# A change to a kernel

A Trainium2 kernel in raw Bass. Each change is traced through the code before it is run; then its result is given, and at the end why.

## The inputs

The reference program's inputs, by name, type and shape:

~~~text
x: float32 [384, 1024]
src: int32 [6528]
dst: int32 [6528]
edge_type_5: int32 [6528]
L0_gnn_edge_type_weights: float32 [4]
L0_gnn_wq: float32 [1024, 1024]
L0_gnn_bq: float32 [1024]
L0_gnn_wk: float32 [1024, 1024]
L0_gnn_bk: float32 [1024]
L0_gnn_wv: float32 [1024, 1024]
L0_gnn_bv: float32 [1024]
L0_gnn_wiq: float32 [1024, 1024]
L0_gnn_biq: float32 [1024]
L0_gnn_wik: float32 [1024, 1024]
L0_gnn_bik: float32 [1024]
L0_gnn_wiv: float32 [1024, 1024]
L0_gnn_biv: float32 [1024]
L0_gnn_wo: float32 [1024, 1024]
L0_gnn_bo: float32 [1024]
L0_ffn_clip_x: float32 [1]
L0_ffn_clip_down: float32 [1]
L0_ffn_w_gate: float32 [352, 1024]
L0_ffn_w_up: float32 [352, 1024]
L0_ffn_w_down: float32 [1024, 352]
~~~

## The kernel

This version passes the check below. Parts that the changes do not touch are left out, as marked.

~~~python
from contextlib import ExitStack
import concourse.bass as bass
from concourse import mybir
F32 = mybir.dt.float32
F32R = mybir.dt.float32r
BF16 = mybir.dt.bfloat16
F16 = mybir.dt.float16
I32 = mybir.dt.int32
ALU = mybir.AluOpType
ACT = mybir.ActivationFunctionType
X_AXIS = mybir.AxisListType.X
AXES = (X_AXIS, mybir.AxisListType.XY)
P = 128
N = 384
NT = N // P
C = 1024
KT = C // P
D = 64
# ... lines 19 to 25 stand in the diff
I_TILES = [(0, P), (P, P), (2 * P, I_F - 2 * P)]
IT = len(I_TILES)
RING = 4
STAGE = 2
PIECES = [slice(q * C // 4, (q + 1) * C // 4) for q in range(4)]
CV, CIV, CQ, CK, CPAIR, CO = 0, 8, 16, 24, 32, 48
CHUNKS = 56
BACK = 30
AHEAD = 2
MAGIC = 1.5 * 2.0 ** 23
HALF = 1536.0
HALF_BITS = 0x6600
NO_EDGE = -1e30
QMAX = 127.0
LN_EPS = 1e-5
# ... lines 41 to 47 stand in the diff
        def sem(name):
            return ctx.enter_context(nc.semaphore(name))
        X = sb("X", [P, NT, C], F32)
        XT = [sb(f"XT{i}", [P, KT, N], F32R) for i in range(2)]
        AT = [sb(f"AT{i}", [P, KT, N], F32R) for i in range(2)]
        QT = [sb(f"QT{i}", [P, KT, N], F32R) for i in range(2)]
        V2 = sb("V2", [P, NT, C], F32)
        stage = sb("stage", [P, STAGE, C], F32)
        ring = [sb(f"ring{i}", [P, RING, C], F32R) for i in range(2)]
        scratch = sb("scratch", [P, 3 * NT * N], F32)
# ... lines 58 to 61 left out
        VA = [sb(f"VA{h}", [P, NT, P], F32R) for h in range(2)]
        guT = sb("guT", [P, KT, 2 * I_F], BF16)
        wdT = sb("wdT", [P, IT, C], BF16)
        ident = sb("ident", [P, P], F32)
        wide = sb("wide", [P, 5 * P], BF16)
        tri = sb("tri", [P, P], BF16)
        place = sb("place", [P, EC], I32)
# ... lines 69 to 78 stand in the diff
        ecol = sb("ecol", [P, 8, EC], F32)
        dup = sb("dup", [P, EC], F32)
        diag = sb("diag", [P, P], F32)
        ew = sb("ew", [P, 8, 4], F32)
        clip = sb("clip", [P, 4, 2], F32)
        stats = sb("stats", [P, NT, 2, 6], F32)
        mv = sb("mv", [P, NT, 2], F32)
# ... lines 86 to 89 left out
        dsc = sb("dsc", [P, KT], F32)
        gmx = sb("gmx", [P, 13], F32)
        nmean = sb("nmean", [P, NT], F32)
        PS = ctx.enter_context(nc.psum_tensor("PS", [P, 8, HC], F32))
        PROJ, TPOSE, OUT = 0, 2, 1
        def score_bank(p, h, m):
            return 2 + h * NT + m if p < 7 else 2 + (2 * m + h) % 4
# ... lines 97 to 109 stand in the diff
        at = KT * N // 2
        xqT = scratch[:, 0:at].bitcast(BF16).rearrange("p (k n) -> p k n", k=KT)
        hq = scratch[:, at:at + IT * N // 2].bitcast(BF16).rearrange("p (i n) -> p i n", i=IT)
        at += IT * N // 2
        units = [area.rearrange("p (k n) -> p k n", k=4)
                 for area in [V2[:, u // 2, u % 2 * HC:(u % 2 + 1) * HC] for u in range(4)]
                 + [stage[:, 1, u * HC:(u + 1) * HC] for u in range(2)]]
        sig, hid = V2[:, :, 0:N], V2[:, :, HC:HC + N]
        down_t = [sig[:, j, :] for j in range(NT)] + [stage[:, :, :].rearrange("p s c -> p (s c)")[:, j * N:(j + 1) * N]
                                                      for j in range(KT - NT)]
        blank = scratch[:, 3 * C:3 * C + N].rearrange("p (a n) -> p a n", a=1)
        gu_ps = PS[:, 2, :].bitcast(F16).rearrange("p (k i) -> p k i", k=KT)
        dn_ps = PS[:, 3, :].bitcast(F16)[:, 0:IT * P].rearrange("p (i o) -> p i o", i=IT)
        WO, GATE, UP, DOWN, RED = ((0, 6), (7, 4), (5, 2)), (2, 5, 1), (0, 7, 3), ((6, 2, 5, 1), (4, 0, 7, 3)), (5, 4)
        TURNED = ((1, 0, 7), (3, 6, 4))
        def wo_chunk(c):
            if c < RING:
                return [ring[i][:, c, :] for i in range(2)]
            area, at_c = (QT, (c - RING) * C) if c < 7 else (AT, 0)
            return [area[i][:, :, :].rearrange("p k n -> p (k n)")[:, at_c:at_c + C] for i in range(2)]
        def turned(hf, m):
            return PS[:, TURNED[hf][m], :].rearrange("p (k n) -> p k n", k=4)
# ... lines 132 to 136 left out
        edges_in = sem("edges_in")
        small_in = sem("small_in")
        bc_in = sem("bc_in")
        bo_added = sem("bo_added")
        consts = sem("consts")
# ... lines 142 to 150 left out
        proj_low = sem("proj_low")
        acc_free = sem("acc_free")
        rows_ready = sem("rows_ready")
        cols_ready = sem("cols_ready")
        blank_ready = sem("blank_ready")
        codes_blank = [sem(f"codes_blank{b}") for b in range(LISTS)]
        place_ready = sem("place_ready")
# ... lines 158 to 164 stand in the diff
        ffn_q = sem("ffn_q")
        ffn_full = sem("ffn_full")
        ffn_evac = sem("ffn_evac")
        s_full = [sem(f"s_full{h}") for h in range(2)]
        s_seen = sem("s_seen")
        s_free = sem("s_free")
# ... lines 171 to 202 left out
        class Chain:
            def __init__(self, eng, s):
                self.eng, self.sem, self.n = eng, s, 0
            def link(self, ins):
                ins.then_inc(self.sem, 1)
                self.n = self.n + 1
            def join(self):
                self.eng.wait_ge(self.sem, self.n)
            def step(self, ins):
                self.link(ins)
                self.join()
        block = ctx.enter_context(nc.Block())
        @block.sync
        def _(sp):
            def load(c, slot):
                sp.dma_start(stage[:, slot, :], weights[bass.ds(c, 1), :, :].rearrange("c p n -> p (c n)")
                             ).then_inc(stage_in[slot], 16)
            def load_ffn(s, turned):
                if turned:
                    sp.wait_ge(ffn_full, turned)
                i, j = s // 4, s % 4
                buf = FFN_BUF[s]
                if j < IT:
                    sp.dma_start(gu_in[buf], w_gate_up[IT * i + j:IT * i + j + 1, :, :].rearrange(
                        "s p (b n) -> p (s b) n", b=2)).then_inc(ffn_in[buf], 16)
                sp.dma_start(dn_in[buf], w_down[s:s + 1, :, :].rearrange("s p n -> p (s n)")
                             ).then_inc(ffn_in[buf], 16)
            for t in range(NT):
                sp.dma_start(X[:, t, :], x[t * P:(t + 1) * P, :]).then_inc(x_in[t], 16)
            for c in range(STAGE):
                load(c, c)
            def chunks(first, last):
                with sp.Fori(first // 2, last // 2) as i:
                    for j in range(2):
                        sp.wait_ge(w_low, 2 * i + (j - 1))
                        load(2 * i + j, j)
# ... lines 239 to 257 stand in the diff
            load_ffn(4, 2)
            next_chunk(11)
# ... lines 260 to 266 stand in the diff
                next_chunk(c)
            chunks(18, CHUNKS)
            for q in range(KT // 2):
                cs = slice(2 * q * P, 2 * (q + 1) * P)
                sp.wait_ge(y_out, 2 * q + 2)
                sp.dma_start(out.rearrange("(m p) c -> p m c", p=P)[:, :, cs], X[:, :, cs]).then_inc(out_done, 16)
            sp.wait_ge(out_done, 16 * (KT // 2))
        @block.gpsimd
        def _(pool):
            pool.memset(ident[:, :], 0.0).then_inc(consts, 1)
            pool.memset(wide[:, :], 0.0).then_inc(consts, 1)
            pool.memset(tri[:, :], 1.0).then_inc(consts, 1)
            pool.memset(ones[:, :], 1.0).then_inc(consts, 1)
            for w in range(4):
                ins = pool.memset(kinds[:, w:w + 1], float(w))
            ins.then_inc(consts, 1)
            pool.wait_ge(consts, 5)
            pool.affine_select(out=ident[:, :], in_=ident[:, :], compare_op=ALU.not_equal, fill=1.0,
                               base=0, pattern=[[-1, P]], channel_multiplier=1).then_inc(consts, 1)
            pool.affine_select(out=wide[:, 2 * P:3 * P], in_=wide[:, 2 * P:3 * P], compare_op=ALU.not_equal,
                               fill=1.0, base=0, pattern=[[-1, P]], channel_multiplier=1).then_inc(consts, 1)
            pool.affine_select(out=tri[:, :], in_=tri[:, :], compare_op=ALU.is_ge,
                               fill=0.0, base=-1, pattern=[[1, P]], channel_multiplier=-1).then_inc(consts, 1)
            pool.memset(minus[:, :], -HALF)
# ... lines 291 to 309 stand in the diff
            chain.link(pool.tensor_scalar(ecol[:, KEY, :], ecol[:, SRC, :], float(N), None, ALU.mult))
            chain.step(pool.tensor_scalar(ecol[:, NEG, :], ecol[:, TYP, :], 0.0, 4.0, ALU.is_lt, ALU.mult))
            chain.link(pool.tensor_tensor(ecol[:, KEY, :], ecol[:, KEY, :], ecol[:, DST, :], ALU.add))
            chain.step(pool.tensor_tensor(ecol[:, TYP, :], ecol[:, TYP, :], ecol[:, NEG, :], ALU.add))
            chain.step(pool.tensor_scalar(ecol[:, TYP, :], ecol[:, TYP, :], 0.25, 1.0, ALU.mult, ALU.add))
            for b in range(LISTS):
                part_b = slice(b * PER_LIST, (b + 1) * PER_LIST)
                ins = pool.tensor_scalar(ecol[:, VAL, part_b], ecol[:, TYP, part_b], 16.0 ** (b + 1), 0.0,
                                         ALU.mult, ALU.add)
            ins.then_inc(cols_ready, 1)
            def low(c, slot):
                pool.wait_ge(w_high, c + 1)
                for piece in PIECES:
                    ins = pool.tensor_tensor(ring[1][:, slot, piece], stage[:, slot % STAGE, piece],
# ... lines 324 to 328 left out
            for i in range(PER_LIST):
                for b in range(LISTS):
# ... lines 331 to 335 left out
                    pool.indirect_dma_start(codes[b].rearrange("(n a) -> n a", a=1),
                                            bass.IndirectOffsetOnAxis(ap=place[:, t:t + 1], axis=0),
                                            ecol[:, VAL, t:t + 1], None, bounds_check=N * N - 1, oob_is_err=False
                                            ).then_inc(scattered[b], 16)
            pool.wait_ge(bo_added, 2 * NT)
            pool.wait_ge(ffn_full, 8)
            for b, area in enumerate((SM[0], SM[1], mask)):
                pool.wait_ge(scattered[b], 16 * PER_LIST)
                pool.dma_start(area, codes[b].rearrange("(m p n) -> p m n", m=NT, p=P)).then_inc(code_back, 16)
# ... lines 345 to 351 left out
            def pair_v(u):
                for h, r in enumerate(ROWS):
                    if u:
                        pool.wait_ge(o_full, 2 * u + h - 1)
                    pool.tensor_copy(VA[h][:, :, r], V2[:, :, u * P + h * D:u * P + h * D + D]).then_inc(vp_high, 1)
                    pool.wait_ge(vp_high, 2 * u + h + 1)
                    pool.sem_inc(vp_seen, 1)
                    pool.tensor_tensor(VA[h][:, :, ROWS[1 - h]], V2[:, :, u * P + h * D:u * P + h * D + D],
# ... lines 360 to 369 left out
            low(51, 3)
            spare_low(52)
            pair_v(7)
            for c in range(53, CHUNKS):
                spare_low(c)
        @block.scalar
# ... lines 376 to 388 stand in the diff
                act.wait_ge(w_used, c + 1)
                act.activation(ring[0][:, slot, :], stage[:, slot % STAGE, :], ACT.Copy).then_inc(w_high, 1)
            def spare_high(c):
                act.wait_ge(stage_in[c % STAGE], 16 * (c // 2 + 1))
                act.wait_ge(w_used, RING + (CO if c == CHUNKS - 1 else CO - 1))
                act.activation(wo_chunk(c - CO)[0], stage[:, c % STAGE, :], ACT.Copy).then_inc(w_high, 1)
            def t_take(tau, bank, dst):
                act.wait_ge(t_full, tau + 1)
                act.activation(dst, PS[:, bank, 0:N], ACT.Copy).then_inc(t_high, 1)
            for m in range(NT):
                act.wait_ge(var_ready, m + 1)
# ... lines 400 to 408 stand in the diff
                with act.Fori(0, 2) as i:
                    for j in range(4):
                        high(2 * i + ((chunk0 + AHEAD + j) // 2), 4 * i + (chunk0 + AHEAD + j), (j + AHEAD) % RING)
                        act.wait_ge(w_used, 4 * i + (RING + chunk0 + j + 1))
                        act.activation(dst[0][:, bass.ds(4 * i + j, 1), :].rearrange("p k n -> p (k n)"),
                                       PS[:, PROJ + j % 2, 0:N], ACT.Identity,
                                       bias=bias[:, bass.ds(4 * i + (bias0 + j), 1)]).then_inc(proj_high, 1)
            act.wait_ge(small_in, 3 * 16)
            def ffn_take(s):
                i, j = s // 4, s % 4
                act.wait_ge(ffn_full, s + 1)
# ... lines 420 to 422 left out
                                   bias=minus[:, 0:1])
                cs, last = slice(s * P, (s + 1) * P), I_TILES[2][1]
                act.activation(wdT[:, 0:2, cs], dn_ps[:, 0:2, :], ACT.Identity, bias=minus[:, 0:1])
                act.activation(wdT[0:last, 2, cs], dn_ps[0:last, 2, :], ACT.Identity, bias=minus[0:last, 0:1]
                               ).then_inc(ffn_evac, 1)
            for s in range(8):
# ... lines 429 to 434 stand in the diff
            for s in range(8):
                high((s + CIV + AHEAD) // 2, s + CIV + AHEAD, (s + AHEAD) % RING)
# ... lines 437 to 443 stand in the diff
                        else:
                            act.wait_ge(w_used, RING + CIV + s + 1)
                        act.activation(V2[:, m, s // 4 * HC:(s // 4 + 1) * HC], PS[:, INNER_V[s // 4][m], :], ACT.Copy
                                       ).then_inc(acc_free, 1)
            chain.step(act.activation(ew[:, 1, :], ew[:, 0, :], ACT.Abs))
            chain.step(act.activation(ew[:, 2, :], ew[:, 1, :], ACT.Exp, scale=-1.0))
# ... lines 450 to 453 left out
            def q_high(t):
                act.wait_ge(w_used, 2 * t + (RING + CPAIR + 1))
                act.activation(Q2[t % 2][0][:, :], PS[:, PROJ, 0:N], ACT.Identity,
                               bias=bias[:, BIAS_IQ + t:BIAS_IQ + t + 1]).then_inc(proj_high, 1)
            def k_high(t):
                act.wait_ge(w_used, 2 * t + (RING + CPAIR + 2))
                act.activation(K2[0][:, :], PS[:, PROJ + (t < 2), 0:N], ACT.Identity,
                               bias=bias[:, BIAS_IK + t:BIAS_IK + t + 1]).then_inc(proj_high, 1)
            def exps(p, h):
                act.wait_ge(greatest_in, 2 * p + h + 1)
                for m in range(NT):
                    ins = act.activation(SM[h][:, m, :], SM[h][:, m, :], ACT.Exp, scale=-1.0,
                                         bias=smx[:, 0, h * NT + m:h * NT + m + 1],
                                         accum_out=smx[:, 2, h * NT + m:h * NT + m + 1])
                ins.then_inc(exp_done, 1)
            def o_take(u, h):
                r = slice(h * D, h * D + D)
                act.wait_ge(o_full, 2 * u + h + 1)
                act.activation(XT[0][r, u, :], PS[r, OUT, 0:N], ACT.Identity,
# ... lines 473 to 525 left out
            chain.step(act.activation(rs[:, 4, :], kinds[:, 0:NT], ACT.Sqrt))
            for m in range(NT):
                act.wait_ge(var_ready, NT + m + 1)
                act.activation(rs[:, 1, m:m + 1], rs[:, 0, m:m + 1], ACT.Sqrt).then_inc(root_ready, 1)
                if m < NT - 1:
                    act.activation(V2[:, m, :], X[:, m, :], ACT.Identity, bias=nmean[:, m:m + 1]).then_inc(centred, 1)
                    act.wait_ge(centred, m + 1)
                    act.wait_ge(red_t, m + 1)
                    act.activation(V2[:, m, :], V2[:, m, :], ACT.Copy, scale=rs[:, 2, m:m + 1]).then_inc(y_scaled, 1)
            chain.step(act.activation(rs[:, 4, :], kinds[:, 0:NT], ACT.Silu))
# ... lines 536 to 542 left out
            for i, (_, iw) in enumerate(I_TILES):
                act.wait_ge(gu_full, 2 * i + 1)
                act.activation(sig[0:iw, i, :], PS[0:iw, GATE[i], 0:N], ACT.Silu,
# ... lines 546 to 548 left out
                act.activation(hid[0:iw, i, :], hid[0:iw, i, :], ACT.Copy,
                               scale=gmx[0:iw, 12:13]).then_inc(ht_ready, 1)
            act.wait_ge(dsc_ready, 1)
            for j in range(KT):
                act.wait_ge(d_full, j + 1)
                act.activation(down_t[j], PS[:, DOWN[0][j % 4], 0:N], ACT.Copy, scale=dsc[:, j:j + 1]).then_inc(d_scaled, 1)
# ... lines 555 to 561 stand in the diff
                              start=True, stop=True)
            spare_columns = slice(N, HC)
            keep_clock(48, spare_columns)
            for m in range(NT):
                pe.wait_ge(y_ready, m + 1)
                for k in range(KT):
                    ins = pe.transpose(PS[:, k, m * P:(m + 1) * P], V2[:, m, k * P:(k + 1) * P], ident[:, :])
# ... lines 569 to 572 left out
            def passes(outs, lhs, rhs, start, stop):
                for n, (a, b) in enumerate(((0, 0), (0, 1), (1, 0))):
                    ins = pe.matmul(outs, lhs[a], rhs[b], start=start and n == 0, stop=stop and n == 2,
                                    skip_group_check=True)
# ... lines 577 to 581 left out
            def part(slot, bank, src, ks, turned=False):
                w = [ring[i][:, slot, :].rearrange("p (k o) -> p k o", k=KT) for i in range(2)]
                for k in ks:
                    if turned:
                        pe.wait_ge(t_low, k + 3)
                    ins = passes(PS[:, PROJ + bank, 0:N], [w[i][:, k, :] for i in range(2)],
# ... lines 588 to 594 left out
            def ffn_turn(s):
                pe.wait_ge(ffn_q, s + 1)
                if s:
                    pe.wait_ge(ffn_evac, s)
                buf = FFN_BUF[s]
                if s % 4 < IT:
                    iw = I_TILES[s % 4][1]
                    for k in range(KT):
                        pe.transpose(gu_ps[:, k, 0:iw], gu_half[buf][0:iw, k // 4, k % 4 * P:(k % 4 + 1) * P],
                                     turner[0:iw, 0:iw])
# ... lines 605 to 627 stand in the diff
                i, j = c // 4, c % 4
                pe.wait_ge(w_low, CIV + c + 1)
                if i == 0:
# ... lines 631 to 638 stand in the diff
                        k = 2 * j + k2
                        ins = passes(PS[:, INNER_V[i][m], :], [AT[s][:, k, m * P:(m + 1) * P] for s in range(2)],
                                     [w[s][:, k2, :] for s in range(2)], k == 0, k == KT - 1)
                    if j == 3 and m < NT - 1:
                        ins.then_inc(iv_full, 1)
                finish(ins)
                if c < 6:
# ... lines 646 to 654 left out
            def score(p, tiles):
                for m in tiles:
                    for n, (a, b) in enumerate(((0, 0), (0, 1), (1, 0))):
                        for h, r in enumerate(ROWS):
                            ins = pe.matmul(PS[:, score_bank(p, h, m), 0:N], Q2[p % 2][a][r, m * P:(m + 1) * P],
# ... lines 660 to 662 left out
            def turn_probs(u, h):
                pe.wait_ge(p_ready, 2 * u + h + 1)
                for m in range(NT):
                    if u == 7 and (h, m) > (1, 0):
                        pe.wait_ge(t_low, 2 + KT + 6 * u + m)
                    for n in range(NT):
                        ins = pe.transpose(PS[:, turn_bank(u, h, m), n * P:(n + 1) * P],
                                           SM[h][:, n, m * P:(m + 1) * P], ident[:, :])
                    ins.then_inc(t_full, 1)
            def weigh(u, h):
# ... lines 673 to 676 left out
                for m in range(NT):
                    for s in range(2):
                        ins = pe.matmul(PS[:, OUT, 0:N], VA[h][:, m, :], PT[h][s][:, m, :],
# ... lines 680 to 712 left out
            def output(m, hf, js):
                for j in js:
# ... lines 715 to 718 left out
                    for k2 in range(2):
                        k = 2 * j + k2
                        ins = passes(PS[:, WO[m][hf], :], [XT[i][:, k, m * P:(m + 1) * P] for i in range(2)],
# ... lines 722 to 756 left out
            def turn_y(m, hf):
                pe.wait_ge(y_scaled, m + 1 if m < NT - 1 else NT + hf)
                for k in range(4):
                    kc = 4 * hf + k
                    ins = pe.transpose(turned(hf, m)[:, k, :], V2[:, m, kc * P:(kc + 1) * P], ident[:, :])
                ins.then_inc(yt_full, 1)
            def spread_max(n, at_col, turns):
                pe.wait_ge(red_t, turns)
                pe.transpose(PS[:, RED[n], 0:P], gmx[:, at_col:at_col + 1].to_broadcast([P, P]), ident[:, :]
# ... lines 766 to 779 left out
            def gate_up(hf, g, i):
                i0, iw = I_TILES[i]
                for k in range(4 * hf, 4 * hf + 4):
                    ins = pe.matmul(PS[0:iw, (GATE, UP)[g][i], 0:N], guT[:, k, g * I_F + i0:g * I_F + i0 + iw],
                                    xqT[:, k, :], start=(k == 0), stop=(k == KT - 1), skip_group_check=True)
# ... lines 785 to 800 left out
            def down(j):
                if j >= 4:
                    pe.wait_ge(d_scaled, j - 3)
                for i, (_, iw) in enumerate(I_TILES):
                    if j == 0:
                        pe.wait_ge(hq_ready, i + 1)
                    ins = pe.matmul(PS[:, DOWN[0][j % 4], 0:N], wdT[0:iw, i, j * P:(j + 1) * P], hq[0:iw, i, :],
                                    start=(i == 0), stop=(i == IT - 1))
                ins.then_inc(d_full, 1)
            def turn_back(j):
# ... lines 811 to 813 left out
                for m in range(NT):
                    ins = pe.transpose(PS[:, DOWN[1][j % 4], m * P:(m + 1) * P], down_t[j][:, m * P:(m + 1) * P], ident[:, :])
# ... lines 816 to 823 left out
        def _(dve):
            chain = Chain(dve, dve_chain)
            dve.sem_inc(t_low, 2)
            dve.sem_inc(proj_low, 2)
            def moments(m):
                for g in range(2):
                    chain.link(dve.bn_stats(stats[:, m, g, :], X[:, m, g * HC:(g + 1) * HC]))
                chain.join()
                chain.step(dve.bn_aggr(mv[:, m, :], stats[:, m, :, :].rearrange("p a b -> p (a b)")))
                dve.tensor_scalar(rs[:, 0, m:m + 1], mv[:, m, 1:2], LN_EPS, None, ALU.add).then_inc(var_ready, 1)
            def norm(n, m):
                v, root, inv, two = (rs[:, c, m:m + 1] for c in range(4))
                dve.wait_ge(root_ready, NT * n + m + 1)
                chain.step(dve.reciprocal(inv, root))
                chain.step(dve.scalar_tensor_tensor(two, inv, v, root, ALU.mult, ALU.add))
                chain.step(dve.tensor_scalar(two, two, 0.5, None, ALU.mult))
                chain.step(dve.reciprocal(inv, two))
                dve.tensor_scalar(V2[:, m, :], X[:, m, :], mv[:, m, 0:1], inv,
                                  ALU.subtract, ALU.mult).then_inc(y_ready, 1)
            dve.wait_ge(consts, 6)
            dve.tensor_scalar(diag[:, :], ident[:, :], 1.75, None, ALU.mult)
# ... lines 845 to 850 left out
            def t_rest(tau, bank, high, low):
                dve.wait_ge(t_high, tau + 1)
                dve.tensor_tensor(low, PS[:, bank, 0:N], high.bitcast(F32), ALU.subtract).then_inc(t_low, 1)
            for k in range(KT):
                t_rest(k, k, XT[0][:, k, :], XT[1][:, k, :])
            SRC, DST, KEY, TYP, NEG, VAL = range(6)
            def tile_low(a, k, b, dst, col):
                dve.wait_ge(proj_high, a + 1)
                at_k = [dst[s][:, bass.ds(k, 1), :].rearrange("p k n -> p (k n)") for s in range(2)]
# ... lines 860 to 875 stand in the diff
                if j < IT:
                    chain.link(dve.tensor_reduce(fsc[:, 0, s, 0:1], gu_in[buf], AXES[1], ALU.max,
                                                 apply_absolute_value=True))
                chain.step(dve.tensor_reduce(fsc[:, 0, s, 1:2], dn_in[buf], AXES[0], ALU.max,
                                             apply_absolute_value=True))
                both = slice(0 if j < IT else 1, 2)
                chain.step(dve.tensor_scalar(fsc[:, 1, s, both], fsc[:, 0, s, both], 1.0 / QMAX, None, ALU.mult))
                chain.step(dve.reciprocal(fsc[:, 2, s, both], fsc[:, 1, s, both]))
                if j < IT:
# ... lines 885 to 891 stand in the diff
                dve.tensor_tensor(ring[1][:, c % RING, :], stage[:, c % STAGE, :], ring[0][:, c % RING, :].bitcast(F32),
# ... lines 893 to 903 stand in the diff
                if 3 < s < 7:
                    ffn_step(s - 4)
            dve.wait_ge(w_low, CIV + 2)
            for s in range(3, 8):
                low(CIV + s - 1)
                ffn_step(s)
            for c in range(CIV + 7, CIV + 10):
                low(c)
            dve.wait_ge(bc_in, 16)
            for s in range(8):
                low(CQ + 2 + s)
                if s < 2 * NT:
                    m, cs = s // 2, slice(s % 2 * HC, (s % 2 + 1) * HC)
                    dve.tensor_tensor(X[:, m, cs], X[:, m, cs], bo_bc[:, cs], ALU.add).then_inc(bo_added, 1)
                tile_low(s + 8, s, s % 2, QT, s + BIAS_Q)
            dve.wait_ge(soft_in, 2)
            chain.step(dve.scalar_tensor_tensor(ew[:, 4, :], ew[:, 0, :], 0.0, ew[:, 3, :], ALU.max, ALU.add))
            chain.step(dve.tensor_scalar(ew[:, 5, :], ew[:, 4, :], 1.0 / SCALE, None, ALU.mult))
            chain.step(dve.tensor_scalar(clip[:, 2, :], clip[:, 1, :], 1.0, None, ALU.add))
            chain.step(dve.reciprocal(clip[:, 3, :], clip[:, 2, :]))
            chain.step(dve.tensor_scalar(clip[:, 2, :], clip[:, 3, :], 1.0 / QMAX, None, ALU.mult))
# ... lines 925 to 931 left out
            chain.step(dve.tensor_tensor(mask, mask, SM[0], ALU.add))
            k_tile(4)
            chain.step(dve.tensor_tensor(mask, mask, SM[1], ALU.add))
            for m in range(NT):
                own = mask[:, m, m * P:(m + 1) * P]
                chain.link(dve.tensor_tensor(own, own, diag[:, :], ALU.add))
            chain.join()
            k_tile(5)
            kind = SM[0].bitcast(I32)
            chain.step(dve.tensor_scalar(kind, mask.bitcast(I32), 21, 3, ALU.logical_shift_right, ALU.bitwise_and))
            chain.step(dve.tensor_scalar(mask, mask, 0.0, NO_EDGE, ALU.is_equal, ALU.mult))
            k_tile(6)
            def weight_of(w):
                chain.step(dve.tensor_scalar(SM[1], kind, kinds[:, w:w + 1], ew[:, 5, w:w + 1], ALU.is_equal, ALU.mult))
                chain.step(dve.tensor_tensor(mask, mask, SM[1], ALU.add))
# ... lines 947 to 950 left out
            def q_low(t):
                dve.wait_ge(proj_high, 2 * t + 25)
                dve.scalar_tensor_tensor(Q2[t % 2][1][:, :], PS[:, PROJ, 0:N], bias[:, BIAS_IQ + t:BIAS_IQ + t + 1],
                                         Q2[t % 2][0][:, :].bitcast(F32), ALU.add, ALU.subtract).then_inc(proj_low, 1)
            def k_low(t):
                dve.wait_ge(proj_high, 2 * t + 26)
                dve.scalar_tensor_tensor(K2[1][:, :], PS[:, PROJ + (t < 2), 0:N], bias[:, BIAS_IK + t:BIAS_IK + t + 1],
                                         K2[0][:, :].bitcast(F32), ALU.add, ALU.subtract).then_inc(proj_low, 1)
            def masked(p, h, tiles):
                for m in tiles:
                    dve.wait_ge(s_full[h], NT * p + m + 1)
                    dve.sem_inc(s_seen, 1)
                    ins = dve.tensor_tensor_reduce(SM[h][:, m, :], PS[:, score_bank(p, h, m), 0:N], mask[:, m, :],
                                                   -SCALE, 3e38, ALU.add, ALU.min,
# ... lines 965 to 969 left out
            def normalise(p, h):
                hs = slice(h * NT, (h + 1) * NT)
                dve.wait_ge(exp_done, 2 * p + h + 1)
                chain.step(dve.reciprocal(smx[:, 3, hs], smx[:, 2, hs]))
                for m in range(NT):
                    ins = dve.tensor_scalar(SM[h][:, m, :], SM[h][:, m, :], smx[:, 3, h * NT + m:h * NT + m + 1],
                                            None, ALU.mult)
                ins.then_inc(p_ready, 1)
            def o_rest(u, h):
                r = ROWS[h]
                dve.wait_ge(o_high, 2 * u + h + 1)
                chain.step(dve.scalar_tensor_tensor(XT[1][r, u, :], PS[r, OUT, 0:N], bias[r, BIAS_IV + u:BIAS_IV + u + 1],
                                                    XT[0][r, u, :].bitcast(F32), ALU.add, ALU.subtract))
                dve.tensor_tensor(XT[1][r, u, :], PS[ROWS[1 - h], OUT, 0:N], XT[1][r, u, :].bitcast(F32), ALU.add
# ... lines 984 to 1023 left out
            def greatest(n):
                dve.wait_ge(red_b, n + 1)
                chain.step(dve.tensor_reduce(gmx[:, 9 + n:10 + n], PS[:, RED[n], 0:P], X_AXIS, ALU.max))
                return dve.reciprocal(gmx[:, 11 + n:12 + n], gmx[:, 9 + n:10 + n])
            most, least, over, under = (smx[:, c, :] for c in range(4))
            for m in range(NT):
                mean, inv = mv[:, m, 0:1], rs[:, 2, m:m + 1]
                for hf in range(2):
# ... lines 1032 to 1034 left out
                    dve.sem_inc(s_seen, 1)
                    dve.tensor_tensor_reduce(X[:, m, cs], PS[:, WO[m][hf], :], X[:, m, cs], 1.0, -3e38,
                                             ALU.add, ALU.max, most[:, t:t + 1]).then_inc(x_added, 1)
                    dve.wait_ge(x_added, t + 1)
                    chain.link(dve.bn_stats(stats[:, m, hf, :], X[:, m, cs]))
                    if t < 2 * NT - 1:
                        chain.link(dve.tensor_reduce(least[:, t:t + 1], X[:, m, cs], X_AXIS, ALU.min))
                chain.join()
                chain.step(dve.bn_aggr(mv[:, m, :], stats[:, m, :, :].rearrange("p a b -> p (a b)")))
                if m < NT - 1:
                    dve.tensor_scalar(nmean[:, m:m + 1], mean, -1.0, None, ALU.mult)
                dve.tensor_scalar(rs[:, 0, m:m + 1], mv[:, m, 1:2], LN_EPS, None, ALU.add).then_inc(var_ready, 1)
                if m == NT - 1:
                    chain.step(dve.tensor_reduce(least[:, t:t + 1], X[:, m, cs], X_AXIS, ALU.min))
                t = 2 * m
                chain.link(dve.tensor_scalar(over[:, m:m + 1], most[:, t:t + 1], most[:, t + 1:t + 2], mean,
                                             ALU.max, ALU.subtract))
                chain.link(dve.tensor_scalar(under[:, m:m + 1], least[:, t:t + 1], least[:, t + 1:t + 2], mean,
                                             ALU.min, ALU.subtract))
                dve.wait_ge(root_ready, NT + m + 1)
                chain.step(dve.reciprocal(inv, rs[:, 1, m:m + 1]))
                chain.link(dve.scalar_tensor_tensor(over[:, m:m + 1], under[:, m:m + 1], -1.0, over[:, m:m + 1],
                                                    ALU.mult, ALU.max))
                chain.step(dve.scalar_tensor_tensor(rs[:, 3, m:m + 1], inv, rs[:, 0, m:m + 1], rs[:, 1, m:m + 1],
                                                    ALU.mult, ALU.add))
                chain.link(dve.tensor_scalar(over[:, m:m + 1], over[:, m:m + 1], clip[:, 2, 0:1], None, ALU.mult))
                chain.step(dve.reciprocal(inv, rs[:, 3, m:m + 1]))
                if m:
                    dve.wait_ge(red_t, m)
                    dve.scalar_tensor_tensor(gmx[:, m:m + 1], over[:, m:m + 1], inv, gmx[:, m - 1:m],
                                             ALU.mult, ALU.max).then_inc(red_t, 1)
                else:
                    dve.tensor_tensor(gmx[:, m:m + 1], over[:, m:m + 1], inv, ALU.mult).then_inc(red_t, 1)
            def last_y(hf):
                cs = slice(hf * HC, (hf + 1) * HC)
                dve.tensor_scalar(V2[:, NT - 1, cs], X[:, NT - 1, cs], mv[:, NT - 1, 0:1], rs[:, 2, NT - 1:NT],
                                  ALU.subtract, ALU.mult).then_inc(y_scaled, 1)
# ... lines 1072 to 1075 left out
            dve.tensor_scalar(wsc[:, :, :], fsc[:, 1, :, 0].rearrange("p (g i) -> p g i", g=2), gmx[:, 9:10], 2.0,
                              ALU.mult, ALU.mult).then_inc(scales_ready, 1)
            def round_off(src, dst):
                chain.step(dve.tensor_scalar(src, src, QMAX, -QMAX - 1.0, ALU.min, ALU.max))
                return dve.tensor_scalar(dst, src, MAGIC, MAGIC, ALU.add, ALU.subtract)
# ... lines 1081 to 1085 left out
            for i, (_, iw) in enumerate(I_TILES):
# ... lines 1087 to 1089 left out
                chain.step(dve.scalar_tensor_tensor(ht, PS[0:iw, UP[i], 0:N], wsc[0:iw, 1, i:i + 1], sg,
                                                    ALU.mult, ALU.mult))
                chain.link(dve.tensor_reduce(gmx[0:iw, 4 + i:5 + i], ht, X_AXIS, ALU.max, apply_absolute_value=True))
                if i == 1:
                    chain.join()
                    chain.link(dve.tensor_scalar(gmx[:, 7:8], gmx[:, 4:5], gmx[:, 5:6], clip[:, 2, 1:2], ALU.max, ALU.mult))
            chain.join()
            dve.scalar_tensor_tensor(gmx[:, 8:9], gmx[:, 6:7], clip[:, 2, 1:2], gmx[:, 7:8], ALU.mult, ALU.max
                                     ).then_inc(red_t, 1)
            greatest(1).then_inc(h_scale, 1)
            dve.tensor_scalar(dsc[:, :], fsc[:, 1, :, 1], gmx[:, 10:11], None, ALU.mult).then_inc(dsc_ready, 1)
# ... lines 1101 to 1103 left out
            for j in range(KT):
                cs = slice(j * P, (j + 1) * P)
                dve.wait_ge(back_full, j + 1)
                dve.tensor_tensor(X[:, :, cs], PS[:, DOWN[1][j % 4], 0:N].rearrange("p (m n) -> p m n", m=NT), X[:, :, cs],
                                  ALU.add).then_inc(y_out, 1)
NAMES = ["x", "weights", "biases", "bias_o", "edge_cols", "edge_rows", "edge_w", "clips",
         "w_gate_up", "w_down"]
def layout(x, src, dst, edge_type_5, L0_gnn_edge_type_weights, L0_gnn_wq, L0_gnn_bq, L0_gnn_wk, L0_gnn_bk,
           L0_gnn_wv, L0_gnn_bv, L0_gnn_wiq, L0_gnn_biq, L0_gnn_wik, L0_gnn_bik, L0_gnn_wiv, L0_gnn_biv,
           L0_gnn_wo, L0_gnn_bo, L0_ffn_clip_x, L0_ffn_clip_down, L0_ffn_w_gate, L0_ffn_w_up, L0_ffn_w_down):
    import numpy as np
    def tiles(w):
        return np.asarray(w).reshape(KT, P, KT, P).transpose(0, 3, 2, 1).reshape(KT, P, C)
    def halves(w):
        return np.asarray(w).reshape(2, HC, 4, 2, P).transpose(0, 2, 4, 3, 1).reshape(8, P, C)
    pairs = np.stack([tiles(L0_gnn_wiq), tiles(L0_gnn_wik)], axis=1).reshape(16, P, C)
    weights = np.concatenate([tiles(L0_gnn_wv), halves(L0_gnn_wiv), tiles(L0_gnn_wq), tiles(L0_gnn_wk), pairs,
                              halves(L0_gnn_wo)])
    biases = np.concatenate([np.asarray(b).reshape(KT, P) for b in
                             (L0_gnn_bv, L0_gnn_bq, L0_gnn_bk, L0_gnn_biq, L0_gnn_bik, L0_gnn_biv)]).T
    ones = np.ones((IT * P - I_F, C), np.float32)
    edge = [np.concatenate([np.asarray(a, np.int32), np.full(EC * P - E, f, np.int32)]).reshape(EC, P)
            for a, f in ((src, -1), (dst, -1), (edge_type_5, 1))]
    return {
# ... lines 1128 to 1134 stand in the diff
                                    ).reshape(2 * IT, P, C),
        "w_down": np.asarray(L0_ffn_w_down).reshape(KT, P, I_F),
    }
def kernel(**inputs):
    import numpy as np
    import concourse.bacc as bacc
    from concourse.bass_utils import run_bass_kernel_spmd
    nc = bacc.Bacc("TRN2", target_bir_lowering=False, num_devices=1)
    arrays = {f"in_{k}": np.ascontiguousarray(v) for k, v in layout(**inputs).items()}
    args = [nc.dram_tensor(f"in_{n}", arrays[f"in_{n}"].shape, mybir.dt.from_np(arrays[f"in_{n}"].dtype),
# ... lines 1145 to 1150 stand in the diff
~~~

## The check

Each version is built for the chip and then run in the instruction-level simulator with its race detector on. The run must end, and the outputs must be finite and agree with the reference within bounds. A version can fail by a data race, a semaphore race, a deadlock, NaN or inf, wrong values, a read of memory that it has not written, or a refusal by the build. The simulator fills memory that was never written with NaN and refuses most reads of bytes that still belong to an earlier tile.

## Change 1, to the kernel above

~~~diff
--- before.py
+++ after.py
@@ -19,7 +19,7 @@
 HC = C // 2
 E = 6528
 EC = 56
-GROUPS = 13
+KEY_TILES = 24
 LISTS = 3
 PER_LIST = E // P // LISTS
 I_F = 352
@@ -41,7 +41,7 @@
 SCALE = 1.0 / D ** 0.5
 BIAS_V, BIAS_Q, BIAS_K, BIAS_IQ, BIAS_IK, BIAS_IV = (KT * i for i in range(6))
 def gnn_ffn(nc, x, weights, biases, bias_o, edge_cols, edge_rows, edge_w, clips,
-            w_gate_up, w_down, codes, out):
+            w_gate_up, w_down, key_list, codes, out):
     with ExitStack() as ctx:
         def sb(name, shape, dt):
             return ctx.enter_context(nc.sbuf_tensor(name, shape, dt))
@@ -69,10 +69,10 @@
         ones = sb("ones", [1, P], F32)
         bias = sb("bias", [P, 6 * KT], F32)
         edges = sb("edges", [P, 3, EC], I32)
-        erow = sb("erow", [2 * EC, P], I32)
-        rows = sb("rows", [2 * EC, P], F16)
-        sel = sb("sel", [2 * EC, EC], F16)
-        later = sb("later", [P, 8, P], BF16)
+        erow = sb("erow", [EC, 2, P], I32)
+        later = sb("later", [P, 4, P], BF16)
+        last_keys = sb("last_keys", [P, E // P - 2 * KEY_TILES, P], F32)
+        krow = last_keys[0:EC, 0:2, :]
         turner = sb("turner", [P, P], F16)
         minus = sb("minus", [P, 1], F32)
         fsc = sb("fsc", [P, 3, 2 * 4, 2], F32)
@@ -97,13 +97,19 @@
         def turn_bank(p, h, m):
             return 2 + h * NT + m if p < 7 else 2 + (h * NT + m) % 4
         INNER_V = ((7, 6, 5), (0, 1, 4))
-        KEYS = 4
+        LATER = PS[:, 4, 0:P]
+        def key_tile(t):
+            if t < KEY_TILES:
+                return scratch[:, t * P:(t + 1) * P]
+            if t < 2 * KEY_TILES:
+                return V2[:, (t - KEY_TILES) // KT, (t - KEY_TILES) % KT * P:((t - KEY_TILES) % KT + 1) * P]
+            return last_keys[:, t - 2 * KEY_TILES, :]
         gu_in = [V2[:, 0:2, HC:C], scratch[:, 0:C].rearrange("p (b c) -> p b c", b=2), V2[:, 0:2, 0:HC]]
         dn_in = [V2[:, 2, HC:HC + I_F], scratch[:, C:C + I_F], V2[:, 2, 0:I_F]]
         gu_half = [a.bitcast(F16).rearrange("p b (c two) -> p b c two", two=2)[:, :, :, 0] for a in gu_in]
         dn_half = [a.bitcast(F16).rearrange("p (c two) -> p c two", two=2)[:, :, 0] for a in dn_in]
-        FFN_BUF = (2, 0, 1, 2, 0, 1, 0, 1)
-        FFN_LANDED = (32, 32, 32, 48, 64, 64, 96, 80)
+        FFN_BUF = (1, 2, 0, 1, 2, 0, 1, 0)
+        FFN_LANDED = (32, 32, 32, 48, 64, 64, 80, 80)
         SM = [scratch[:, h * NT * N:(h + 1) * NT * N].rearrange("p (t n) -> p t n", t=NT) for h in range(2)]
         mask = scratch[:, 2 * NT * N:3 * NT * N].rearrange("p (t n) -> p t n", t=NT)
         bo_bc = scratch[:, C + I_F:2 * C + I_F]
@@ -158,7 +164,10 @@
         scattered = [sem(f"scattered{b}") for b in range(LISTS)]
         code_back = sem("code_back")
         pool_chain = sem("pool_chain")
-        key_full = sem("key_full")
+        keys_out = sem("keys_out")
+        keys_in = [sem(f"keys_in{i}") for i in range(2)]
+        tri_in = sem("tri_in")
+        dup_seen = sem("dup_seen")
         key_used = sem("key_used")
         ffn_in = [sem(f"ffn_in{i}") for i in range(3)]
         iv_full = sem("iv_full")
@@ -239,19 +248,32 @@
             def next_chunk(c):
                 sp.wait_ge(w_low, c - 1)
                 load(c, c % STAGE)
+            def load_keys(dst, first, n, landed):
+                sp.dma_start(dst, key_list[first * P:(first + n) * P].rearrange("(a n) -> a n", a=1).to_broadcast([P, n * P])
+                             ).then_inc(landed, 16)
+            sp.wait_ge(rows_ready, 1)
+            sp.dma_start(key_list.rearrange("(e p) -> e p", p=P), krow[0:E // P, 0, :]).then_inc(keys_out, 16)
+            sp.wait_ge(keys_out, 16)
+            load_keys(scratch[:, 0:KEY_TILES * P], 0, KEY_TILES, keys_in[0])
             next_chunk(2)
             sp.wait_ge(t_full, KT)
+            load_keys(V2[:, :, :].rearrange("p m c -> p (m c)"), KEY_TILES, KEY_TILES, keys_in[1])
+            load_keys(last_keys[:, :, :].rearrange("p t n -> p (t n)"), 2 * KEY_TILES, E // P - 2 * KEY_TILES, keys_in[1])
+            next_chunk(3)
+            next_chunk(4)
+            sp.wait_ge(key_used, 1)
             load_ffn(0, 0)
-            next_chunk(3)
-            load_ffn(1, 0)
-            next_chunk(4)
-            load_ffn(2, 0)
             next_chunk(5)
             sp.wait_ge(blank_ready, 1)
             for b in range(LISTS):
                 sp.dma_start(codes[b].rearrange("(m p n) -> p m n", m=NT, p=P), blank.to_broadcast([P, NT, N])
                              ).then_inc(codes_blank[b], 16)
-            for c in range(6, 10):
+            next_chunk(6)
+            sp.wait_ge(key_used, 2)
+            load_ffn(1, 0)
+            next_chunk(7)
+            load_ffn(2, 0)
+            for c in range(8, 10):
                 next_chunk(c)
             load_ffn(3, 1)
             next_chunk(10)
@@ -260,7 +282,7 @@
             load_ffn(5, 3)
             next_chunk(12)
             next_chunk(13)
-            load_ffn(6, 5)
+            load_ffn(6, 4)
             next_chunk(14)
             load_ffn(7, 6)
             for c in range(15, 18):
@@ -291,19 +313,16 @@
             pool.memset(gmx[:, 4:4 + IT], 0.0)
             pool.memset(fsc[:, :, :, :], 1.0)
             pool.memset(turner[:, :], 0.0).then_inc(consts, 1)
-            pool.memset(sel[:, :], 0.0).then_inc(consts, 1)
-            pool.wait_ge(consts, 10)
+            pool.wait_ge(consts, 9)
             pool.affine_select(out=turner[:, :], in_=turner[:, :], compare_op=ALU.not_equal, fill=1.0,
                                base=0, pattern=[[-1, P]], channel_multiplier=1).then_inc(consts, 1)
             pool.memset(scratch[:, 3 * C:3 * C + N], 0.0).then_inc(blank_ready, 1)
             chain = Chain(pool, pool_chain)
-            chain.step(pool.affine_select(out=sel[:, :], in_=sel[:, :], compare_op=ALU.not_equal, fill=float(N),
-                                          base=0, pattern=[[-1, EC]], channel_multiplier=1))
-            pool.affine_select(out=sel[:, :], in_=sel[:, :], compare_op=ALU.not_equal, fill=1.0,
-                               base=-EC, pattern=[[-1, EC]], channel_multiplier=1).then_inc(rows_ready, 1)
             SRC, DST, KEY, TYP, NEG, VAL = range(6)
             pool.wait_ge(edges_in, 2 * 16)
-            pool.tensor_copy(rows[:, :], erow[:, :]).then_inc(rows_ready, 1)
+            chain.link(pool.tensor_copy(krow[:, 1, :], erow[:, 1, :]))
+            chain.step(pool.tensor_scalar(krow[:, 0, :], erow[:, 0, :], float(N), 0.0, ALU.mult, ALU.add))
+            pool.tensor_tensor(krow[:, 0, :], krow[:, 0, :], krow[:, 1, :], ALU.add).then_inc(rows_ready, 1)
             chain.link(pool.tensor_copy(ecol[:, SRC, :], edges[:, 0, :]))
             chain.link(pool.tensor_copy(ecol[:, DST, :], edges[:, 1, :]))
             chain.step(pool.tensor_scalar(ecol[:, TYP, :], edges[:, 2, :], 4.0, -1.0, ALU.min, ALU.add))
@@ -376,13 +395,13 @@
         def _(act):
             chain = Chain(act, act_chain)
             act.dma_start(edges[:, :, :], edge_cols).then_inc(edges_in, 16)
-            act.dma_start(erow[:, :], edge_rows).then_inc(edges_in, 16)
+            act.dma_start(erow[:, :, :], edge_rows).then_inc(edges_in, 16)
             act.dma_start(bias[:, :], biases).then_inc(small_in, 16)
             act.dma_start(ew[:, 0, :], edge_w.rearrange("(a n) -> a n", a=1).to_broadcast([P, 4])
                           ).then_inc(small_in, 16)
             act.dma_start(clip[:, 0, :], clips.rearrange("(a n) -> a n", a=1).to_broadcast([P, 2])
                           ).then_inc(small_in, 16)
-            act.wait_ge(consts, 11)
+            act.wait_ge(consts, 10)
             chain.step(act.activation(rs[:, 4, :], kinds[:, 0:NT], ACT.Sqrt))
             def high(c2, c, slot):
                 act.wait_ge(stage_in[slot % STAGE], 16 * (c2 + 1))
@@ -400,9 +419,6 @@
                 act.activation(rs[:, 1, m:m + 1], rs[:, 0, m:m + 1], ACT.Sqrt).then_inc(root_ready, 1)
                 if m < AHEAD:
                     high(0, m, m)
-                if m == 1:
-                    act.dma_start(bo_bc, bias_o.rearrange("(a n) -> a n", a=1).to_broadcast([P, C])
-                                  ).then_inc(bc_in, 16)
             for k in range(KT):
                 t_take(k, k, XT[0][:, k, :])
             def early(dst, chunk0, bias0):
@@ -429,6 +445,9 @@
                 high((s + AHEAD) // 2, s + AHEAD, (s + AHEAD) % RING)
                 if s == 7:
                     ffn_take(0)
+                if s == 4:
+                    act.wait_ge(key_used, 1)
+                    act.dma_start(bo_bc, bias_o.rearrange("(a n) -> a n", a=1).to_broadcast([P, C])).then_inc(bc_in, 16)
                 act.wait_ge(w_used, RING + s + 1)
                 act.activation(AT[0][:, s, :], PS[:, PROJ + s % 2, 0:N], ACT.Identity,
                                bias=bias[:, BIAS_V + s:BIAS_V + s + 1]).then_inc(proj_high, 1)
@@ -437,7 +456,7 @@
                 if s < 7:
                     ffn_take(s + 1)
                 if s % 4 == 3:
-                    act.wait_ge(ffn_full, (4, 8)[s // 4])
+                    act.wait_ge(ffn_full, (5, 8)[s // 4])
                     for m in range(NT):
                         if m < NT - 1:
                             act.wait_ge(iv_full, 2 * (s // 4) + m + 1)
@@ -555,7 +574,7 @@
         @block.tensor
         def _(pe):
             pe.sem_inc(w_used, RING)
-            pe.wait_ge(consts, 11)
+            pe.wait_ge(consts, 10)
             def keep_clock(n, columns=slice(0, N), bank=0):
                 for _ in range(n):
                     pe.matmul(PS[:, bank, columns], wide[:, 0:P], wide[:, 0:columns.stop - columns.start],
@@ -605,23 +624,11 @@
                 for t, (i0, iw) in enumerate(I_TILES):
                     ins = pe.transpose(dn_ps[0:iw, t, :], dn_half[buf][:, i0:i0 + iw], turner[:, :])
                 ins.then_inc(ffn_full, 1)
-            def keys(g):
-                if g > 1:
-                    pe.wait_ge(key_used, g - 1)
-                for n in range(4):
-                    e = 4 * g + n
-                    ins = pe.matmul(PS[:, KEYS + g % 2, n * P:(n + 1) * P],
-                                    sel[:, e:e + 1].to_broadcast([2 * EC, P]), rows[:, :], start=True, stop=True,
-                                    skip_group_check=True)
-                ins.then_inc(key_full, 1)
             for s in range(8):
                 begin(s, s)
                 finish(part(s % RING, s % 2, XT, range(KT), turned=s == 0))
                 if s == 0:
-                    pe.wait_ge(rows_ready, 2)
-                for g in (2 * s, 2 * s + 1):
-                    if g < 13:
-                        keys(g)
+                    pe.matmul(LATER, wide[:, 2 * P:3 * P], tri[:, :], start=True, stop=True).then_inc(tri_in, 1)
                 if s > 5:
                     ffn_turn(s - 6)
             for c in range(8):
@@ -631,8 +638,8 @@
                     pe.wait_ge(proj_low, 2 * j + 4)
                 w = [ring[s][:, c % RING, :].rearrange("p (k o) -> p k o", k=2) for s in range(2)]
                 for m in range(NT):
-                    if c == 0 and m == 2:
-                        pe.wait_ge(key_used, 13)
+                    if c == 4 and m == 2:
+                        pe.wait_ge(key_used, 2)
                     if c == 4 and m == 0:
                         pe.wait_ge(proj_low, 8 + 2)
                     for k2 in range(2):
@@ -860,16 +867,11 @@
                 dve.scalar_tensor_tensor(at_k[1], PS[:, PROJ + b, 0:N], bias[:, bass.ds(col, 1)],
                                          at_k[0].bitcast(F32), ALU.add, ALU.subtract).then_inc(proj_low, 1)
             dve.wait_ge(small_in, 3 * 16)
-            def once(g):
-                if g > 1:
-                    dve.wait_ge(key_used, g - 1)
-                dve.wait_ge(key_full, g + 1)
-                for n in range(4):
-                    e = 4 * g + n
-                    ins = dve.scalar_tensor_tensor(later[:, g % 2 * 4 + n, :], PS[:, KEYS + g % 2, n * P:(n + 1) * P],
-                                                   ecol[:, KEY, e:e + 1], tri[:, :], ALU.is_equal, ALU.mult,
-                                                   accum_out=dup[:, e:e + 1])
-                ins.then_inc(key_used, 1)
+            def once(t):
+                if t > 3:
+                    dve.wait_ge(dup_seen, t - 3)
+                dve.scalar_tensor_tensor(later[:, t % 4, :], key_tile(t), ecol[:, KEY, t:t + 1], LATER,
+                                         ALU.is_equal, ALU.mult, accum_out=dup[:, t:t + 1]).then_inc(dup_seen, 1)
             def ffn_step(s):
                 buf, j = FFN_BUF[s], s % 4
                 dve.wait_ge(ffn_in[buf], FFN_LANDED[s])
@@ -885,7 +887,7 @@
                     dve.tensor_scalar(gu_in[buf], gu_in[buf], fsc[:, 2, s, 0:1], MAGIC + HALF_BITS, ALU.mult, ALU.add)
                 dve.tensor_scalar(dn_in[buf], dn_in[buf], fsc[:, 2, s, 1:2], MAGIC + HALF_BITS, ALU.mult, ALU.add
                                   ).then_inc(ffn_q, 1)
-            dve.wait_ge(consts, 11)
+            dve.wait_ge(consts, 10)
             dve.wait_ge(cols_ready, 1)
             def low(c):
                 dve.wait_ge(w_high, c + 1)
@@ -893,11 +895,18 @@
                                   ALU.subtract).then_inc(w_low, 1)
             for s in range(8):
                 tile_low(s, s, s % 2, AT, BIAS_V + s)
-                for g in (2 * s, 2 * s + 1):
-                    if g < GROUPS:
-                        once(g)
-                if s == 6:
-                    dve.wait_ge(key_used, GROUPS)
+                if s == 0:
+                    dve.wait_ge(tri_in, 1)
+                    dve.wait_ge(keys_in[0], 16)
+                if s == 2:
+                    dve.wait_ge(keys_in[1], 2 * 16)
+                if s < 4:
+                    for t in range(12 * s, 12 * s + 12 if s < 3 else E // P):
+                        once(t)
+                if s % 2 and s < 4:
+                    dve.wait_ge(dup_seen, (KEY_TILES, E // P)[s // 2])
+                    dve.sem_inc(key_used, 1)
+                if s == 4:
                     used = slice(0, LISTS * PER_LIST)
                     dve.scalar_tensor_tensor(place[:, used], dup[:, used], 2.0 ** 20, ecol[:, KEY, used], ALU.mult, ALU.add
                                              ).then_inc(place_ready, 1)
@@ -1128,7 +1137,7 @@
         "x": np.asarray(x), "weights": weights, "biases": np.ascontiguousarray(biases),
         "bias_o": np.asarray(L0_gnn_bo),
         "edge_cols": np.ascontiguousarray(np.stack(edge).transpose(2, 0, 1)),
-        "edge_rows": np.concatenate(edge[:2]),
+        "edge_rows": np.ascontiguousarray(np.stack(edge[:2]).transpose(1, 0, 2)),
         "edge_w": np.asarray(L0_gnn_edge_type_weights),
         "clips": np.concatenate([np.asarray(L0_ffn_clip_x), np.asarray(L0_ffn_clip_down)]),
         "w_gate_up": np.concatenate([np.asarray(L0_ffn_w_gate), ones, np.asarray(L0_ffn_w_up), ones]
@@ -1145,6 +1154,7 @@
                            kind="ExternalInput").ap() for n in NAMES]
     out = nc.dram_tensor("out", (N, C), F32, kind="ExternalOutput").ap()
     codes = [nc.dram_tensor(f"codes{b}", (N * N,), F32, kind="Internal").ap() for b in range(LISTS)]
-    gnn_ffn(nc, *args, codes, out)
+    key_list = nc.dram_tensor("key_list", (E,), F32, kind="Internal").ap()
+    gnn_ffn(nc, *args, key_list, codes, out)
     result = run_bass_kernel_spmd(nc, [arrays], core_ids=[0])
     return result.results[0]["out"]
~~~

### Trace

1. The hunks in order.
 - Constants: `GROUPS` goes and `KEY_TILES = 24` arrives. The signature gains `key_list`.
 - SBUF: `erow` becomes [56,2,128], `rows` and `sel` go, and `later` halves. `last_keys` [P,3,128] F32 arrives, with `krow` as a view of it.
 - PSUM: `KEYS` (banks 4 and 5) becomes `LATER` = bank 4, columns 0:128. `key_tile(t)` maps 51 tiles to `scratch`, `V2` and `last_keys`.
 - `FFN_BUF` is permuted and `FFN_LANDED` changes at s = 6 from 96 to 80.
 - Semaphores: `key_full` goes; `keys_out`, `keys_in[2]`, `tri_in` and `dup_seen` arrive.
 - SP: key list store, three broadcast loads, moved ffn loads, `load_ffn(6, 4)`.
 - Pool: `consts` loses one increment; the keys are formed in `krow`.
 - ACT: `consts` 10, the `bo_bc` load moves to s == 4, and `ffn_full` (5, 8) replaces (4, 8).
 - PE: `keys(g)` becomes one matmul, and the `key_used` gate moves to c == 4.
 - DVE: new `once(t)`, with `place` at s == 4.
 - Host: `edge_rows` is transposed and a DRAM `key_list` is added.

2. `consts` count. Five memset increments are followed by three selects (8), the turner memset (9), `wait_ge(consts, 9)`, and the turner select (10). ACT, PE and DVE wait for 10. The removal of `sel` is matched everywhere printed.

3. Key values. The host stack gives [56,2,128], so `erow[e,0,p]` is src of edge 128e+p. Pool copies dst to `krow[:,1]` and writes 384·src to `krow[:,0]`. `chain.step` waits for both, then the add increments `rows_ready`. The largest key is below 147456, exact in fp32. `ecol[p,KEY,e]` is the same src·384+dst, so the equality means what it meant before. The int32 input with F32 output has the form of the `ecol` lines.

4. Does the last load overwrite `krow` while it is still being read? `krow` is `last_keys[0:56, 0:2]`. SP waits `rows_ready` 1, stores 51 rows to `key_list`, then `sp.wait_ge(keys_out, 16)`. The Trainium skill says on DMA that only the full 16 means all data landed. Therefore the store has read `krow` and DRAM holds the list before any load, and Pool's read of `krow[:,1]` ended before `rows_ready`.

5. Tile coverage. `scratch` 0:3072 holds t 0..23, and blank is 3072:3456, so they are disjoint. V2's 3072 floats hold t 24..47: t=24 is m 0, column 0; t=47 is m 2, columns 896:1024. `last_keys` holds 48..50. The sources start at 0, 24·128 and 48·128 and end at 6528. DVE runs 0–11, 12–23, 24–35, 36–50 for s = 0..3. It waits `keys_in[0]` 16 before t=0 and `keys_in[1]` 32, the total of both loads, before t=24. No tile is read unwritten.

6. V2 before the keys: the normalised y lies there until the transposes have read it. SP waits `t_full` KT before the V2 load. The increment's line is left out, but each k take on ACT needs `t_full` k+1, so KT covers all eight columns.

7. `LATER`. The identity block `wide[:, 2P:3P]` times `tri` gives `tri` in fp32. Is bank 4 still in use from the y transposes? `part` for s=0 waits `t_low` up to k+3 = 10, which is 2 plus all eight rests, so ACT and DVE have left bank 4. DVE waits `tri_in` 1 before reading. The next printed PE write there is `INNER_V[1][2]` = 4, at c ≥ 4, m = 2, gated by `key_used` 2. `INNER_V[0][2]` = 5 no longer needs the gate, since keys do not use bank 5. The operands of `once` are one SBUF tensor, one SBUF pointer scalar and one PSUM tensor; the skill allows VectorE one PSUM tensor input. The accumulator is F32.

8. The `later` ring: t=4 waits `dup_seen` 1, t=50 waits 47, so op t−4 is complete. At s=1 `dup_seen` 24 precedes `key_used` 1; at s=3, 51 precedes 2. `place` at s=4 therefore reads finished `dup` columns.

9. Scratch reuse. `load_ffn(0)` fills buffer 1 (`scratch` 0:1376) after `key_used` 1; `bo_bc` (1376:2400) is loaded on ACT after the same value. Neither meets a live key tile. V2 buffers 2 and 0 are loaded after `key_used` 2.

10. FFN counts, two transfers unless s%4 == 3. Buffer 1 takes s 0,3,6: 32, 48, 80. Buffer 2 takes 1,4: 32, 64. Buffer 0 takes 2,5,7: 32, 64, 80. The table (32,32,32,48,64,64,80,80) agrees. Reuse waits: s=3 needs turn 0 (`ffn_full` 1), s=4 needs 2, s=5 needs 3, s=6 needs turn 3 (4), s=7 needs turn 5 (6). All match. ACT's low-half V2 write at s=3 must follow turn 4, the last use of buffer 2: 5 is right; the high half waits 8.

11. Can SP's new waits close a cycle? `key_used` 1 needs `proj_high` 2, thus ACT s=0 and 1 with chunks 2 and 3; SP has loaded 2, 3 and 4 first. `key_used` 2 needs `proj_high` 4, thus chunks up to 5; SP has issued 5 and 6 before that wait, and `next_chunk(6)` needs `w_low` 5, from chunk 4's `high` at s=2. ACT's s=4 wait needs only `key_used` 1. DVE's ffn steps at s=4, 5, 6 need loads issued after those values. `load_ffn(3, 1)` needs PE turn 0, which follows part 6 and `ffn_q` 1 from s=4. `ffn_take(4)` already needs `ffn_full` 5, from PE's turns ahead of c=3 if they follow the `if c < 6` line (its body is left out). No cycle appears.

12. Space: removed 512+256+112+2048 = 2928 B, added 1024+1024+1536 = 3584 B, so growth is 656 B per partition. Lines 58–61 and 86–89 are left out, so the total cannot be formed; the large printed tensors leave the margin uncertain. Four more semaphores are needed, of the 256 on the core, of which some are reserved.

13. Weighing: no fault follows from the printed lines. The riskiest new access is the `last_keys` load over `krow`, closed by `sp.wait_ge(keys_out, 16)`; next is bank 4, closed by `pe.wait_ge(key_used, 2)`. The remaining doubt is the unseen space total. The forecast is a pass.

Verdict before the run: it passes the check (chance of passing: 86 in 100).

### Result

The version passed the check. It also gave the right result on a Trainium2 chip.

## Why change 1 passed

A near version failed with a data race:

~~~text
RaceCondition: Single-core race (core 0)
WRITE(later) without proper synchronization with prior op WRITE(later) which is DVE instruction #38, but this WRITE is only synchronized with DVE instructions through #36.
[cut]
~~~

From that version to this one:

~~~diff
--- before.py
+++ after.py
@@ -71,7 +71,7 @@
         edges = sb("edges", [P, 3, EC], I32)
         erow = sb("erow", [EC, 2, P], I32)
-        krow = sb("krow", [EC, 2, P], F32)
-        later = sb("later", [P, 2, P], BF16)
+        later = sb("later", [P, 4, P], BF16)
         last_keys = sb("last_keys", [P, E // P - 2 * KEY_TILES, P], F32)
+        krow = last_keys[0:EC, 0:2, :]
         turner = sb("turner", [P, P], F16)
         minus = sb("minus", [P, 1], F32)
@@ -869,5 +869,7 @@
             dve.wait_ge(small_in, 3 * 16)
             def once(t):
-                dve.scalar_tensor_tensor(later[:, t % 2, :], key_tile(t), ecol[:, KEY, t:t + 1], LATER,
+                if t > 3:
+                    dve.wait_ge(dup_seen, t - 3)
+                dve.scalar_tensor_tensor(later[:, t % 4, :], key_tile(t), ecol[:, KEY, t:t + 1], LATER,
                                          ALU.is_equal, ALU.mult, accum_out=dup[:, t:t + 1]).then_inc(dup_seen, 1)
             def ffn_step(s):
~~~

The place likeliest to break is the scratch output `later`, which every `once(t)` overwrites although only the `accum_out` in `dup` is wanted. In this version tile t writes slot `t % 4`, and `if t > 3: dve.wait_ge(dup_seen, t - 3)` holds it until tile t − 4, the slot's last writer, has incremented `dup_seen`. For t = 4 that is value 1 (tile 0); for t = 50 it is 47 (tile 46).

The near version had `later[:, t % 2, :]` and no wait inside `once`, so tiles t and t + 2 wrote the same bytes on one engine with tile t + 1 and no wait on `dup_seen` between them, apart from the pairs that the wait for 24 at s = 1 separates. The message reports a WRITE(later) against an earlier WRITE(later), DVE instruction #38, while the later one was synchronised only through #36. It does not name the second instruction; likely the two are tiles t and t + 2.

The deciding rule comes from the message: program order on DVE does not order two writes to the same bytes; a wait or an explicit drain must. The Trainium skill's Vector page measures the related same-engine read-after-write hazard, not this write pair. The passing kernel before the change had the guard `if g > 1: dve.wait_ge(key_used, g - 1)` over eight slots.

The trace in hindsight. Step 8 decided it: it recounts the ring of four against `dup_seen` and names tile t − 4, exactly the lines the near version lacked. Step 13 ranked the `krow` overlay and bank 4 as riskiest, while the known failure lay in the ring of step 8. Step 6 rested on a left-out increment, step 11 on the left-out body after `if c < 6`, and step 12 could not form the space total. The pass settles the space doubt for the build and the cycle doubt for this run; the correct result on the chip agrees.

To carry over. When a change replaces grouped writes to a throwaway output by single ones on DVE, check that each write that reuses a slot is held by a wait or an explicit drain behind the last writer of its slot, with the ring depth and a wait's offset counted together.
